# A change to a kernel

A Trainium2 kernel in raw Bass. Each change is traced through the code before it is run; then its result is given, and at the end why.

## The inputs

From the reference program:

~~~python
kernel_name = 'mk_gnn_resnorm_d2_gnn_r8_998bb6'
~~~

The reference program's inputs, by name, type and shape:

~~~text
x: float32 [6250, 256]
src: int32 [106250]
dst: int32 [106250]
L0_gnn_gamma: float32 [256]
L0_gnn_beta: float32 [256]
L0_gnn_W_l: float32 [256, 256]
L0_gnn_b_l: float32 [256]
L0_gnn_W_r: float32 [256, 256]
L1_gnn_W1l: float32 [256, 256]
L1_gnn_b1l: float32 [256]
L1_gnn_W1r: float32 [256, 256]
L1_gnn_W2l: float32 [256, 256]
L1_gnn_b2l: float32 [256]
L1_gnn_W2r: float32 [256, 256]
L1_gnn_W3l: float32 [256, 256]
L1_gnn_b3l: float32 [256]
L1_gnn_W3r: float32 [256, 256]
~~~

## The kernel

This version passes the check below. Parts that the changes do not touch are left out, as marked.

~~~python
from contextlib import ExitStack
import concourse.bass as bass
from concourse import mybir
P = 128
NODES = 6250
D = 256
EDGES = 106250
NT = -(-NODES // P)
NPAD = NT * P
ET = -(-EDGES // P)
EPAD = ET * P
KH = D // P
LAYERS = 4
# ... lines 14 to 21 left out
GP = 112
GC = NG // GP
# ... lines 24 to 27 left out
CHUNK_WIDTH = [P] + [P // 2] * (CH - 1)
CHUNK_BASE = [0] + [min(max(j * P * NODES // EDGES - P // 4, 0), P // 2) for j in range(1, CH)]
KW = GD * NT
PT = 7
# ... lines 32 to 38 left out
AX_X = mybir.AxisListType.X
F16 = mybir.dt.float16
F32 = mybir.dt.float32
I32 = mybir.dt.int32
U32 = mybir.dt.uint32
class Mem:
    def __init__(self, nc, ctx):
        self.nc, self.ctx = nc, ctx
    def sb(self, name, shape, dt=F32):
        return self.ctx.enter_context(self.nc.sbuf_tensor(name, shape, dt))
    def ps(self, name, shape, dt=F32):
        return self.ctx.enter_context(self.nc.psum_tensor(name, shape, dt))
    def sem(self, name):
        return self.ctx.enter_context(self.nc.semaphore(name))
class Shared:
    def __init__(self, mem):
        self.ident = mem.sb("ident", [P, P])
        self.ident16 = mem.sb("ident16", [P, P], F16)
        self.ones = mem.sb("ones", [P, P])
        self.eps = mem.sb("eps", [P, 1])
        self.iota = mem.sb("iota", [P, KW], F16)
        self.vec = mem.sb("vec", [P, 6, D])
        self.key_t = mem.sb("key_t", [P, GW * GP], F16)
        self.lo_t = mem.sb("lo_t", [P, GW * GP], F16)
        self.chunk_src = mem.sb("chunk_src", [P, CC * GP], I32)
# ... lines 64 to 70 stand in the diff
    plan_t = mem.sb("w_plan", [GP, 4, CC])
    first_dst = mem.sb("w_first_dst", [GP, GC])
    row_f = mem.sb("w_row_f", [GP, GC + CC])
    row_i = mem.sb("w_row_i", [GP, GC + CC], I32)
# ... lines 75 to 87 left out
    lo = mem.sb("w_lo", [GP, GC, P])
# ... lines 89 to 91 left out
    ps_t = [mem.ps(f"w_ps{i}", [P, 512]) for i in range(8)]
    made = mem.sem("w_made")
    heads_in = mem.sem("w_heads_in")
    params_in = mem.sem("w_params_in")
# ... lines 96 to 106 left out
    turned = mem.sem("w_turned")
    total_ready = mem.sem("w_total_ready")
# ... lines 109 to 114 stand in the diff
             for i in range(0, n, PER)]
    assert len(BANKS) <= 8
    def wide(columns, n=GC):
        return columns.unsqueeze(2).to_broadcast([GP, n, P])
    with nc.Block() as block:
        @block.sync
        def _(sp):
# ... lines 122 to 130 stand in the diff
                           allow_small_or_imprecise_dtypes=True).then_inc(made, 1)
            nc.gpsimd.memset(sh.ident[:], 0.0).then_inc(made, 1)
            nc.gpsimd.iota(sh.iota[:], pattern=[[1, KW]], base=0, channel_multiplier=0,
                           allow_small_or_imprecise_dtypes=True).then_inc(made, 1)
            nc.gpsimd.memset(sh.ones[:], 1.0).then_inc(made, 1)
            nc.gpsimd.memset(sh.eps[:], EPS).then_inc(made, 1)
# ... lines 137 to 159 left out
        def _(act):
            for c in range(GC + CC):
# ... lines 162 to 174 stand in the diff
                    last = nc.tensor.transpose(ps_t[b][:, c * GP:(c + 1) * GP], source[:, i + c, :],
                                               sh.ident[0:GP, 0:GP])
                last.then_inc(turned, 1)
            pe.wait_ge(total_ready, 1)
            pe.wait_ge(copied, 1)
            nc.tensor.matmul(ps_t[0][0:1, 0:2], sh.ones[0:GP, 0:1], total[:], start=True, stop=True).then_inc(total_done, 1)
        @block.vector
        def _(dve):
            steps = [0]
            def link(ins):
# ... lines 185 to 190 stand in the diff
            for c in range(GC + CC):
                first = first_dst[:, c:c + 1] if c < GC else plan_t[:, 0, c - GC:c - GC + 1]
# ... lines 193 to 195 left out
                                        ALU.is_lt).then_inc(compared, 1)
            dve.wait_ge(ranked, GC + CC)
# ... lines 198 to 203 stand in the diff
            link(nc.vector.scalar_tensor_tensor(out=start_f[:], in0=row_f[:, 0:GC], scalar=float(P), in1=in_row[:],
# ... lines 205 to 210 stand in the diff
            nc.vector.tensor_tensor(chunk_dst[:], pairs[:, :, :, 1], wide(plan_t[:, 2, :], CC),
                                    ALU.subtract).then_inc(chunks_ready, 1)
# ... lines 213 to 219 left out
            link(nc.vector.tensor_scalar(low_bits[:], pairs[:, :, :, 0], P - 1, None, ALU.bitwise_and))
            nc.vector.tensor_copy(lo[:], low_bits[:]).then_inc(lo_ready, 1)
            nc.vector.tensor_scalar(bits[:], pairs[:, :, :, 0], 7, None, ALU.logical_shift_right).then_inc(v, 1)
            steps[0] += 1
# ... lines 224 to 229 stand in the diff
            whole, rest = DT * P // GD // GP, DT * P // GD % GP
            flat = sh.deg[:].rearrange("p c j -> p (c j)")
            link(nc.vector.tensor_reduce(strips_deg[:, 0:1], flat[:, 0:GD * whole], AX_X, ALU.add))
            link(nc.vector.memset(strips_deg[:, 1:2], 0.0))
            link(nc.vector.tensor_reduce(strips_deg[0:rest, 1:2], flat[0:rest, GD * whole:GD * (whole + 1)], AX_X,
                                         ALU.add))
            link(nc.vector.tensor_tensor(total[:, 1:2], total[:, 1:2], strips_deg[:, 0:1], ALU.add))
            link(nc.vector.tensor_tensor(total[:, 1:2], total[:, 1:2], strips_deg[:, 1:2], ALU.add))
            nc.vector.tensor_reduce(total[:, 0:1], flat, AX_X, ALU.add).then_inc(total_ready, 1)
# ... lines 239 to 246 stand in the diff
    agg_dram = nc.dram_tensor("g_agg", (NPAD, D + 1), F32, kind="Internal").ap()
    earlier = mem.sb("g_earlier", [P, P])
    zero = mem.sb("g_zero", [P, D + 1])
    pair = mem.sb("g_pair", [P, 2], I32)
# ... lines 251 to 254 left out
    before = mem.sb("g_before", [P, P])
# ... lines 256 to 267 left out
    stats = mem.sb("g_stats", [P, 6])
    mv = mem.sb("g_mv", [P, 2])
# ... lines 270 to 294 left out
    NODE_STEPS = [11, 4, 4, 11]
# ... lines 296 to 301 left out
    def gpsimd(pool):
# ... lines 303 to 310 left out
        for layer in range(LAYERS):
# ... lines 312 to 314 left out
            with pool.Fori(0, ET) as t:
# ... lines 316 to 322 left out
                pool.indirect_dma_start(
                    out=old[:], out_offset=None, in_=agg_dram,
                    in_offset=bass.IndirectOffsetOnAxis(ap=pair[:, 1:2].bitcast(U32), axis=0),
                    bounds_check=NPAD - 1, oob_is_err=False).then_inc(old_in, 16)
# ... lines 327 to 329 left out
                pool.indirect_dma_start(
                    out=agg_dram, out_offset=bass.IndirectOffsetOnAxis(ap=put_idx[:].bitcast(U32), axis=0),
                    in_=new[:], in_offset=None,
                    bounds_check=NPAD - 1, oob_is_err=False).then_inc(put_out, 16)
# ... lines 334 to 339 stand in the diff
            sp.dma_start(rows(h_dram[0], i), y[:]).then_inc(node_out, 16)
# ... lines 341 to 343 left out
        sp.dma_start(rows(h_dram[0], NT - 1), y[:]).then_inc(node_out, 16)
# ... lines 345 to 374 left out
    def vector(dve):
        def norm(source, at, roots):
            nc.vector.bn_stats(stats[:], source).then_inc(v, 1)
            dve.wait_ge(v, at + 1)
            nc.vector.memset(spare[:], 0.0)
            nc.vector.bn_aggr(mv[:], stats[:]).then_inc(v, 1)
            dve.wait_ge(v, at + 2)
            nc.vector.tensor_scalar_add(col[:, 0:1], mv[:, 1:2], EPS).then_inc(v, 1)
            dve.wait_ge(root, roots)
            nc.vector.reciprocal(col[:, 2:3], col[:, 1:2]).then_inc(v, 1)
            dve.wait_ge(v, at + 4)
            return nc.vector.tensor_scalar(z[:] if source is not y[:] else y[:], source, mv[:, 0:1],
# ... lines 387 to 392 stand in the diff
            norm(h_t[:], at, i + 1).then_inc(v, 1)
            dve.wait_ge(v, at + 5)
            nc.vector.tensor_tensor(z[:], z[:], vec[:, 4, :], ALU.mult).then_inc(v, 1)
            dve.wait_ge(v, at + 6)
            nc.vector.tensor_tensor(z[:], z[:], vec[:, 5, :], ALU.add).then_inc(v, 1)
# ... lines 398 to 400 left out
        for layer in range(LAYERS):
# ... lines 402 to 423 left out
            with dve.Fori(0, NT) as i:
                steps = NODE_STEPS[layer]
# ... lines 426 to 439 left out
                else:
# ... lines 441 to 451 left out
                    nc.vector.reciprocal(col[:, 2:3], col[:, 1:2]).then_inc(v, 1)
                    dve.wait_ge(v, at + 9)
                    nc.vector.tensor_scalar(y[:], z[:], mv[:, 0:1], col[:, 2:3], ALU.subtract,
                                            ALU.mult).then_inc(v, 1)
# ... lines 456 to 458 left out
            if layer == 0:
# ... lines 460 to 466 stand in the diff
                at = t * EDGE_STEPS + v_at_edges(layer)
                pe.wait_ge(v, at + 2)
                nc.tensor.transpose(ps_dst[:], dst_wide[:], ident[:]).then_inc(turned_dst, 1)
# ... lines 470 to 472 left out
            with pe.Fori(0, NT) as i:
                pe.wait_ge(v, i * NODE_STEPS[layer] + v_at_nodes(layer) + 3)
                for k in range(KH):
                    nc.tensor.transpose(ps_turn[:, 0, k, :], mean_t[:, k * P:(k + 1) * P], ident[:])
                    last = nc.tensor.transpose(ps_turn[:, 1, k, :], h_t[:, k * P:(k + 1) * P], ident[:])
                last.then_inc(turn_done, 1)
                pe.wait_ge(ready, 1 + i * 2 + 2 * NT * layer + 1)
                for side in range(2):
                    for k in range(KH):
                        last = nc.tensor.matmul(ps_out[:], turned[:, side, k, :], w[:, layer, side, k, :],
# ... lines 483 to 485 left out
class Strip:
    def __init__(self, layer, half, odd):
        self.layer, self.half, self.odd = layer, half, odd
        self.s = 2 * half + odd
        self.q = layer * NS + self.s
        self.slot = (layer * NS + odd) % 2
        self.index = 0 if self.is_strip(0) else 3 * self.s - 1
    def is_strip(self, s):
        return isinstance(self.s, int) and self.s == s
# ... lines 495 to 515 left out
    strip = Strip(0, (tile - DT + 1) // 2, (tile - DT + 1) % 2) if tile >= DT else Strip(0, tile // 4, tile // 2 % 2)
# ... lines 517 to 519 left out
def for_strips(eng, layer, body):
    body(Strip(layer, 0, 0))
    body(Strip(layer, 0, 1))
    with eng.Fori(0, (NS - 3) // 2) as k:
# ... lines 524 to 533 stand in the diff
    return range(SG * h // NT, SG * (h + 1) // NT)
TURN_AT, ROOT_AT, PROJECT_AT, Y_AT, SQRT_AT, APART = 0, 2, 5, 7, 12, 14
CHUNKS_END, GATHER_OUT_AT = NT - 3, NT - 2
# ... lines 537 to 552 stand in the diff
        self.w = sb("f_w", [P, 2, 2, KH, D])
        self.sums_t = sb("f_sums_t", [P, KH, SW])
        self.sums_g = sb("f_sums_g", [P, KH, P])
        self.msg = sb("f_msg", [P, CH, 2 * D], F16)
        self.hot_dst = sb("f_hot_dst", [P, HD, P], F16)
        self.idx = sb("f_idx", [P, 2, CH], I32)
        self.pace = sb("f_pace", [P, 2])
# ... lines 560 to 603 stand in the diff
        self.a_out = [sem(f"f_a_out{b}") for b in range(2)]
# ... lines 605 to 611 stand in the diff
        self.dst_hot = sem("f_dst_hot")
# ... lines 613 to 619 stand in the diff
        self.y_part = sem("f_y_part")
# ... lines 621 to 623 left out
        self.stat_done = sem("f_stat_done")
        self.var_done = sem("f_var_done")
        self.dev_done = sem("f_dev_done")
        self.rstd_done = sem("f_rstd_done")
# ... lines 628 to 631 left out
    def tensor(self, pe):
        nc, sh = self.nc, self.sh
# ... lines 634 to 641 left out
        def turn(strip, u):
            i = strip.tile(u)
            for k in range(KH):
                for part in range(2):
                    last = nc.tensor.matmul(self.ps_root[:, k, :],
# ... lines 647 to 649 left out
        def project(strip, u):
# ... lines 651 to 663 left out
            for k in range(KH):
                last = nc.tensor.matmul(self.ps_proj[:, 1, :], self.root_t[:, k, :],
                                        self.w[:, strip.layer % 2, 1, k, :], start=(k == 0), stop=(k == KH - 1))
            last.then_inc(self.proj_done, 1)
        def add_chunk(strip, j):
# ... lines 669 to 674 left out
            for k in range(KH):
                for part in range(2):
                    last = nc.tensor.matmul(
# ... lines 678 to 682 left out
        def body(strip, dense=True):
# ... lines 684 to 686 left out
            for h in range(NT):
# ... lines 688 to 697 left out
                if dense:
                    if h == 0:
                        wait(pe, self.agg_out, strip.q)
                        if layer == 0:
                            pe.wait_ge(self.a_built, (SG // 2) * (strip.s + 1))
                        else:
# ... lines 704 to 711 stand in the diff
                                self.ps_agg[:, k, 0:width], self.hp[:, layer % 2, h, part, k * P:(k + 1) * P],
                                self.a_sb[:, b, h, 0:width], start=(h == 0 and part == 0),
                                stop=(h == NT - 1 and part == 1))
                    if h == NT - 1:
                        last.then_inc(self.agg_done, 1)
# ... lines 717 to 720 left out
                        project(done, u)
# ... lines 722 to 732 stand in the diff
            for_strips(pe, layer, body)
        body(Strip(LAYERS, 0, 0), dense=False)
    def scalar(self, act):
        nc, sh = self.nc, self.sh
        def keep(strip, j):
            if j == 0:
                wait(act, self.agg_done, strip.s - 1)
                wait(act, self.a_out[strip.slot], 16 * strip.half)
# ... lines 741 to 744 left out
        def body(strip, dense=True):
            done = strip.before()
            for h in range(NT):
                if done and h == 0:
                    act.wait_ge(self.agg_done, done.q + 1)
                    wait(act, self.proj_done, done.layer * NT + done.index)
                    nc.scalar.activation(self.sums_t[:], self.ps_agg[:, :, 0:SW],
                                         ACT.Copy).then_inc(self.agg_out, 1)
                for u in done.parts if done else ():
                    n = done.done_before(u)
                    if at(h, ROOT_AT, done, u):
                        act.wait_ge(self.turned, n + 1)
                        wait(act, self.proj_done, n)
# ... lines 758 to 764 stand in the diff
                        if g % 2:
                            keep(strip.next(), g // 2)
                if dense and h == GATHER_OUT_AT and not strip.is_strip(0):
                    tiles = strip.layer * (NS - 1) + strip.s
                    act.wait_ge(self.chunk_done, CH * tiles)
                    if done:
# ... lines 771 to 779 stand in the diff
            for_strips(act, layer, body)
        body(Strip(LAYERS, 0, 0), dense=False)
    def gpsimd(self, pool):
        nc, sh = self.nc, self.sh
        def gather(strip):
# ... lines 785 to 788 left out
            for r in range(CH // CS):
# ... lines 790 to 793 left out
                nc.gpsimd.tensor_tensor(self.pace[:, 0:1], self.pace[:, 1:2], self.pace[:, 1:2],
                                        ALU.add).then_inc(self.paced, 1)
# ... lines 796 to 800 left out
        def body(strip):
# ... lines 802 to 812 stand in the diff
    def vector(self, dve):
        nc, sh, vec = self.nc, self.sh, self.sh.vec
        steps = [0]
        def link(ins):
            steps[0] += 1
            ins.then_inc(self.prep, 1)
            dve.wait_ge(self.prep, steps[0])
# ... lines 820 to 832 left out
        def finish(done, u):
            layer, n, i = done.layer, done.done_before(u), done.tile(u)
            norm = layer in NORM_LAYERS
            m = NORM_LAYERS[layer] * NT + done.order(u) if norm else None
            y, z = self.y[:], self.res[:, u, :]
            if layer < LAYERS - 1:
                hi, lo = (self.hp[:, (layer + 1) % 2, bass.ds(i, 1), part, :].rearrange("p a d -> p (a d)")
# ... lines 840 to 848 left out
            def own():
                dve.wait_ge(self.y_part, n + 1)
                nc.vector.scalar_tensor_tensor(out=y, in0=self.ps_proj[:, 1, :],
                                               scalar=self.c_root[:, layer:layer + 1], in1=y, op0=ALU.mult,
                                               op1=ALU.add).then_inc(self.y_done, 1)
            def residual():
                dve.wait_ge(self.res_in[u], 16 * (NORM_LAYERS[layer] * PER_PART[u] + done.turn(u) + 1))
                dve.wait_ge(self.y_done, n + 1)
# ... lines 857 to 873 stand in the diff
                    dve.wait_ge(self.z_done, m + 1)
                    nc.vector.tensor_scalar(hi, z, self.scale[:, 1:2], None, ALU.mult).then_inc(self.hi_done, 1)
                else:
                    dve.wait_ge(self.y_done, n + 1)
                    nc.vector.tensor_scalar_max(hi, y, 0.0).then_inc(self.hi_done, 1)
            def second_part():
                dve.wait_ge(self.hi_done, n + 1)
                source, factor, op = (z, self.scale[:, 1:2], ALU.mult) if norm else (y, 0.0, ALU.max)
                nc.vector.scalar_tensor_tensor(out=lo, in0=source, scalar=factor, in1=hi, op0=op,
                                               op1=ALU.subtract).then_inc(self.piece_done, 1)
            steps = [neighbours, own]
# ... lines 885 to 889 left out
        def body(strip, dense=True):
            done = strip.before()
            steps = {u: finish(done, u) for u in done.parts} if done else {}
            pending = []
            for h in range(NT):
# ... lines 895 to 903 left out
                for u in done.parts if done else ():
# ... lines 905 to 965 stand in the diff
        for layer in range(LAYERS):
            link(nc.vector.tensor_scalar(self.c_sum[:, layer, :], self.deg_n[:], self.c_root[:, layer:layer + 1], None,
                                         ALU.mult))
# ... lines 969 to 972 left out
        body(Strip(LAYERS, 0, 0), dense=False)
    def sync(self, sp):
# ... lines 975 to 990 left out
        def body(strip, dense=True):
# ... lines 992 to 1000 left out
            if done and done.layer in NORM_LAYERS:
                norm = NORM_LAYERS[done.layer]
# ... lines 1003 to 1009 left out
            for u in done.parts if done else ():
                if done.layer in NORM_LAYERS:
                    sp.wait_ge(self.z_done, norm * NT + done.order(u) + 1)
                    sp.dma_start(rows(target, done.tile(u)), self.res[:, u, :]).then_inc(self.z_out[u], 16)
                if done.layer < LAYERS - 1:
                    sp.wait_ge(self.piece_done, done.done_before(u) + 1)
                    sp.dma_start(rows(self.h_dram[done.layer + 1], done.tile(u)),
                                 self.hp[:, (done.layer + 1) % 2, bass.ds(done.tile(u), 1)].rearrange(
# ... lines 1018 to 1043 stand in the diff
                for u in range(3):
                    sp.wait_ge(self.z_out[u], 16 * PER_PART[u])
            for_strips(sp, layer, body)
        body(Strip(LAYERS, 0, 0), dense=False)
        for u in range(3):
            sp.wait_ge(self.z_out[u], 2 * 16 * PER_PART[u])
def build(nc, x, heads, edges, dst_rows, plan, weights, vectors, out):
    with ExitStack() as ctx:
# ... lines 1052 to 1061 stand in the diff
            dense = pe.value_load(sh.dense[:], min_val=0, max_val=1)
            with pe.If(dense):
                fast.tensor(pe)
# ... lines 1065 to 1094 left out
def kernel(**inputs):
# ... lines 1096 to 1105 left out
    vec = np.stack([np.asarray(inputs[n]) for n in
# ... lines 1107 to 1111 left out
    plan = np.stack([tile_dst, j, tile_dst + np.array(CHUNK_BASE)[j], np.array(CHUNK_WIDTH)[j]], axis=1)
# ... lines 1113 to 1128 left out
~~~

## The check

Each version is built for the chip and then run in the instruction-level simulator with its race detector on. The run must end, and the outputs must be finite and agree with the reference within bounds. A version can fail by a data race, a semaphore race, a deadlock, NaN or inf, wrong values, a read of memory that it has not written, or a refusal by the build. The simulator fills memory that was never written with NaN and refuses most reads of bytes that still belong to an earlier tile.

## Change 1, to the kernel above

~~~diff
--- before.py
+++ after.py
@@ -64,7 +64,139 @@
         self.chunk_dst = mem.sb("chunk_dst", [P, CC * GP])
         self.deg = mem.sb("deg", [GP, GC, GD])
         self.dense = mem.sb("dense", [1, 1], I32)
-def find_windows(nc, mem, sh, heads, edges, dst_rows, plan, vectors):
+def wait(eng, sem, value):
+    if isinstance(value, int) and value <= 0:
+        return
+    eng.wait_ge(sem, value)
+class Features:
+    def __init__(self, nc, mem, part, shared, x, weights):
+        self.nc, self.sh, self.x, self.weights = nc, shared, x, weights
+        sb, sem = mem.sb, mem.sem
+        self.h_dram = [nc.dram_tensor(f"h_dram{i}", (NPAD, 2 * D), F16, kind="Internal").ap()
+                       for i in range(LAYERS)]
+        self.hp = sb("hp", [P, 2, NT, 2, D], F16)
+        self.scale = sb("scale", [P, LAYERS])
+        self.c_root = sb("c_root", [P, LAYERS])
+        self.h_out = sem("h_out")
+        sb, sem, ps = part.sb, part.sem, part.ps
+        self.unscale = sb("p_unscale", [P, LAYERS])
+        self.after = sb("p_after", [P, LAYERS])
+        self.bound = sb("p_bound", [P, LAYERS])
+        self.vec_abs = sb("p_vec_abs", [P, 6 * D])
+        self.vec_max = sb("p_vec_max", [P, 6])
+        self.row_max = sb("p_row_max", [P, 2])
+        self.stats = sb("p_stats", [P, PT, 6])
+        self.mv = sb("p_mv", [P, PT, 2])
+        self.dev = sb("p_dev", [P, PT])
+        self.rstd = sb("p_rstd", [P, PT])
+        self.shift = sb("p_shift", [P, PT])
+        work = self.hp[:, 1].rearrange("p t c d -> p (t c d)").bitcast(F32)
+        n = PT * D
+        self.x_tiles = [work[:, b * n:(b + 1) * n].rearrange("p (t d) -> p t d", t=PT) for b in range(2)]
+        self.x_norm = [work[:, (2 + b) * n:(3 + b) * n].rearrange("p (t d) -> p t d", t=PT) for b in range(2)]
+        self.w_abs = work[:, 4 * n:4 * n + 8 * D]
+        self.x_in = [sem(f"p_x_in{b}") for b in range(2)]
+        self.bound_in = sem("p_bound_in")
+        self.steps_done = sem("p_steps_done")
+        self.abs_done = sem("p_abs_done")
+        self.rows_done = sem("p_rows_done")
+        self.x_var = sem("p_x_var")
+        self.x_dev = sem("p_x_dev")
+        self.x_shift = sem("p_x_shift")
+        self.x_normed = sem("p_x_normed")
+        self.x_pieces = sem("p_x_pieces")
+        self.steps = 0
+    def link(self, dve, ins):
+        self.steps += 1
+        ins.then_inc(self.steps_done, 1)
+        dve.wait_ge(self.steps_done, self.steps)
+    def load_weights(self, sp):
+        sp.dma_start(self.w_abs, self.weights[:, 1:3].rearrange("p l s k d -> p (l s k d)")).then_inc(self.bound_in, 16)
+    def load(self, sp, it):
+        wait(sp, self.x_normed, it - 1)
+        sp.dma_start(self.x_tiles[it % 2], self.x[it * PT * P:(it + 1) * PT * P, :].rearrange(
+            "(t p) d -> p t d", p=P)).then_inc(self.x_in[it % 2], 16)
+    def store(self, sp, it):
+        sp.wait_ge(self.x_pieces, it + 1)
+        sp.dma_start(self.h_dram[0][it * PT * P:(it + 1) * PT * P, :].rearrange("(t p) d -> p t d", p=P),
+                     self.hp[:, 0, it * PT:(it + 1) * PT].rearrange("p t c d -> p t (c d)")
+                     ).then_inc(self.h_out, 16)
+    def sum_rows(self, pe, bank):
+        pe.wait_ge(self.abs_done, 1)
+        for j in range(8):
+            last = self.nc.tensor.matmul(bank[:, (j // 4) * D:(j // 4 + 1) * D], self.sh.ones[:],
+                                         self.w_abs[:, j * D:(j + 1) * D], start=(j % 4 == 0), stop=(j % 4 == 3))
+        last.then_inc(self.rows_done, 1)
+    def magnitudes(self, dve):
+        nc, vec = self.nc, self.sh.vec
+        dve.wait_ge(self.bound_in, 16)
+        nc.vector.tensor_scalar(self.w_abs.bitcast(I32), self.w_abs.bitcast(I32), 0x7FFFFFFF, None,
+                                ALU.bitwise_and).then_inc(self.abs_done, 1)
+        self.link(dve, nc.vector.tensor_scalar(
+            self.vec_abs[:].bitcast(I32), vec[:].rearrange("p v d -> p (v d)").bitcast(I32), 0x7FFFFFFF, None,
+            ALU.bitwise_and))
+        self.link(dve, nc.vector.tensor_reduce(self.vec_max[:], self.vec_abs[:].rearrange("p (v d) -> p v d", v=6),
+                                               AX_X, ALU.max))
+    def scales(self, dve, bank):
+        nc, vec, top = self.nc, self.sh.vec, float(D) ** 0.5
+        def link(ins):
+            self.link(dve, ins)
+        dve.wait_ge(self.rows_done, 1)
+        link(nc.vector.tensor_reduce(self.row_max[:], bank[:].rearrange("p (l d) -> p l d", l=2), AX_X, ALU.max))
+        link(nc.vector.scalar_tensor_tensor(out=self.bound[:, 0:1], in0=self.vec_max[:, 4:5], scalar=top,
+                                            in1=self.vec_max[:, 5:6], op0=ALU.mult, op1=ALU.add))
+        link(nc.vector.memset(self.bound[:, 1:2], top))
+        link(nc.vector.scalar_tensor_tensor(out=self.bound[:, 2:3], in0=self.row_max[:, 0:1], scalar=top,
+                                            in1=self.vec_max[:, 1:2], op0=ALU.mult, op1=ALU.add))
+        link(nc.vector.scalar_tensor_tensor(out=self.bound[:, 3:4], in0=self.row_max[:, 1:2],
+                                            scalar=self.bound[:, 2:3], in1=self.vec_max[:, 2:3], op0=ALU.mult,
+                                            op1=ALU.add))
+        link(nc.vector.tensor_scalar_max(self.bound[:], self.bound[:], 1e-20))
+        link(nc.vector.tensor_scalar(self.bound[:].bitcast(I32), self.bound[:].bitcast(I32), 0x7F800000, None,
+                                     ALU.bitwise_and))
+        link(nc.vector.tensor_scalar_mul(self.unscale[:], self.bound[:], 2.0 ** -14))
+        link(nc.vector.reciprocal(self.scale[:], self.unscale[:]))
+        link(nc.vector.memset(self.after[:], 1.0))
+        link(nc.vector.tensor_copy(self.after[:, 1:3], self.scale[:, 2:4]))
+        link(nc.vector.tensor_tensor(self.c_root[:], self.unscale[:], self.after[:], ALU.mult))
+        for row, factor in ((1, self.after[:, 1:2]), (2, self.after[:, 2:3]), (4, self.scale[:, 0:1]),
+                            (5, self.scale[:, 0:1])):
+            link(nc.vector.tensor_scalar(vec[:, row, :], vec[:, row, :], factor, None, ALU.mult))
+    def measure(self, dve, it):
+        xt = self.x_tiles[it % 2]
+        dve.wait_ge(self.x_in[it % 2], 16 * (it // 2 + 1))
+        for t in range(PT):
+            last = self.nc.vector.bn_stats(self.stats[:, t, :], xt[:, t, :])
+        self.link(dve, last)
+        wait(dve, self.x_normed, it)
+        for t in range(PT):
+            last = self.nc.vector.bn_aggr(self.mv[:, t, :], self.stats[:, t, :])
+        last.then_inc(self.x_var, 1)
+    def deviations(self, act, it):
+        act.wait_ge(self.x_var, it + 1)
+        self.nc.scalar.activation(self.dev[:], self.mv[:, :, 1], ACT.Sqrt, bias=self.sh.eps[:]).then_inc(self.x_dev, 1)
+    def factors(self, dve, it):
+        dve.wait_ge(self.x_dev, it + 1)
+        self.link(dve, self.nc.vector.reciprocal(self.rstd[:], self.dev[:]))
+        self.nc.vector.scalar_tensor_tensor(out=self.shift[:], in0=self.mv[:, :, 0], scalar=-1.0, in1=self.rstd[:],
+                                            op0=ALU.mult, op1=ALU.mult).then_inc(self.x_shift, 1)
+    def norm(self, act, it):
+        act.wait_ge(self.x_shift, it + 1)
+        wait(act, self.x_pieces, it - 1)
+        for t in range(PT):
+            last = self.nc.scalar.activation(self.x_norm[it % 2][:, t, :], self.x_tiles[it % 2][:, t, :],
+                                             ACT.Identity, bias=self.shift[:, t:t + 1], scale=self.rstd[:, t:t + 1])
+        last.then_inc(self.x_normed, 1)
+    def pieces(self, dve, it):
+        nc, vec, xn = self.nc, self.sh.vec, self.x_norm[it % 2]
+        hi, lo = (self.hp[:, 0, it * PT:(it + 1) * PT, part, :] for part in range(2))
+        dve.wait_ge(self.x_normed, it + 1)
+        self.link(dve, nc.vector.tensor_tensor(xn, xn, vec[:, 4:5, :].to_broadcast([P, PT, D]), ALU.mult))
+        self.link(dve, nc.vector.tensor_tensor(xn, xn, vec[:, 5:6, :].to_broadcast([P, PT, D]), ALU.add))
+        self.link(dve, nc.vector.tensor_scalar_max(hi, xn, 0.0))
+        nc.vector.scalar_tensor_tensor(out=lo, in0=xn, scalar=0.0, in1=hi, op0=ALU.max,
+                                       op1=ALU.subtract).then_inc(self.x_pieces, 1)
+def find_windows(nc, mem, sh, feat, heads, edges, dst_rows, plan, vectors):
     heads_i = mem.sb("w_heads_i", [GP, ET], I32)
     heads_f = mem.sb("w_heads_f", [GP, ET])
     below = mem.sb("w_below", [GP, 2, ET])
@@ -109,6 +241,8 @@
     total_done = mem.sem("w_total_done")
     copied = mem.sem("w_copied")
     PER = 4
+    BATCHES = NT // PT
+    FIRST, SECOND = 2, 2
     TURNS = ((chunks_ready, chunk_src, CC, sh.chunk_src), (chunks_ready, chunk_dst, CC, sh.chunk_dst),
              (lo_ready, lo, GW, sh.lo_t), (key_ready, key, GW, sh.key_t))
     BANKS = [(ready, source, i, min(PER, n - i), target) for ready, source, n, target in TURNS
@@ -122,9 +256,15 @@
             sp.dma_start(heads_i[:], heads).then_inc(heads_in, 16)
             sp.dma_start(plan_t[:].rearrange("p a c -> p (a c)"), plan.rearrange("p a c -> p (a c)")
                          ).then_inc(heads_in, 16)
+            feat.load_weights(sp)
             sp.dma_start(sh.vec[:].rearrange("p v d -> p (v d)"),
                          vectors.rearrange("p v d -> p (v d)")).then_inc(params_in, 16)
-            sp.wait_ge(params_in, 16)
+            for it in range(BATCHES):
+                feat.load(sp, it)
+                if it >= 2:
+                    feat.store(sp, it - 2)
+            feat.store(sp, BATCHES - 2)
+            feat.store(sp, BATCHES - 1)
         @block.gpsimd
         def _(pool):
             nc.gpsimd.iota(first_dst[:], pattern=[[GD * GP, GC]], base=0, channel_multiplier=GD,
@@ -162,13 +302,20 @@
                 act.wait_ge(compared, c + 1)
                 nc.scalar.activation(below[:, c % 2, :], below[:, c % 2, :], ACT.Copy,
                                      accum_out=row_f[:, c:c + 1]).then_inc(ranked, 1)
+            for it in range(FIRST + SECOND):
+                feat.deviations(act, it)
+                feat.norm(act, it)
             for b, (_, _, i, n, target) in enumerate(BANKS):
                 act.wait_ge(turned, b + 1)
                 nc.scalar.activation(target[:, i * GP:(i + n) * GP], ps_t[b][:, 0:n * GP],
                                      ACT.Copy).then_inc(copied, 1)
+            for it in range(FIRST + SECOND, BATCHES):
+                feat.deviations(act, it)
+                feat.norm(act, it)
         @block.tensor
         def _(pe):
             pe.wait_ge(made, 7)
+            feat.sum_rows(pe, ps_t[7])
             for b, (ready, source, i, n, _) in enumerate(BANKS):
                 pe.wait_ge(ready, 1)
                 for c in range(n):
@@ -185,6 +332,14 @@
                 steps[0] += 1
                 ins.then_inc(v, 1)
                 dve.wait_ge(v, steps[0])
+            def batches(start, end):
+                for it in range(start, end + 1):
+                    if it < end:
+                        feat.measure(dve, it)
+                    if it > start:
+                        feat.pieces(dve, it - 1)
+                    if it < end:
+                        feat.factors(dve, it)
             dve.wait_ge(heads_in, 32)
             link(nc.vector.tensor_copy(heads_f[:], heads_i[:]))
             dve.wait_ge(made, 1)
@@ -198,6 +353,9 @@
             link(nc.vector.tensor_scalar(row_f[:], row_f[:], -1.0, 0.0, ALU.add, ALU.max))
             link(nc.vector.tensor_tensor(row_f[:, GC:GC + CC], row_f[:, GC:GC + CC], plan_t[:, 1, :], ALU.add))
             nc.vector.tensor_copy(row_i[:], row_f[:]).then_inc(rows_ready, 1)
+            feat.magnitudes(dve)
+            feat.scales(dve, ps_t[7])
+            batches(0, FIRST)
             dve.wait_ge(rows_in, 16 * GC)
             link(nc.vector.tensor_tensor(rel[:], row_dst[:], wide(first_dst[:]), ALU.is_lt))
             link(nc.vector.tensor_reduce(in_row[:], rel[:], AX_X, ALU.add))
@@ -205,6 +363,7 @@
                                                 op0=ALU.mult, op1=ALU.add))
             link(nc.vector.tensor_scalar(start_f[:], start_f[:], float(EPAD - P), 2.0, ALU.min, ALU.mult))
             nc.vector.tensor_copy(start_i[:], start_f[:]).then_inc(starts_ready, 1)
+            batches(FIRST, FIRST + SECOND)
             dve.wait_ge(chunks_in, 16 * CC)
             pairs = chunk[:].rearrange("p c (e t) -> p c e t", t=2)
             link(nc.vector.tensor_copy(chunk_src[:], pairs[:, :, :, 0]))
@@ -224,6 +383,7 @@
             link(nc.vector.tensor_tensor(rel[:], pairs[:, :, :, 1], wide(first_dst[:]), ALU.subtract))
             nc.vector.scalar_tensor_tensor(out=key[:], in0=rel[:], scalar=float(NT), in1=bits[:], op0=ALU.mult,
                                            op1=ALU.add).then_inc(key_ready, 1)
+            batches(FIRST + SECOND, BATCHES)
             for j in range(GD):
                 link(nc.vector.tensor_scalar(row_dst[:].bitcast(F32), rel[:], float(j), None, ALU.is_equal))
                 link(nc.vector.tensor_reduce(sh.deg[:, :, j], row_dst[:].bitcast(F32), AX_X, ALU.add))
@@ -239,8 +399,9 @@
             dve.wait_ge(total_done, 1)
             link(nc.vector.tensor_scalar(both[:], ps_t[0][0:1, 0:2], float(EPAD), None, ALU.is_equal))
             link(nc.vector.tensor_tensor(sh.dense[:], both[:, 0:1], both[:, 1:2], ALU.mult))
-def general(nc, mem, shared, x, edges, weights, out):
-    ident, vec = shared.ident, shared.vec
+def general(nc, mem, shared, x, edges, weights, vectors, out):
+    ident = shared.ident
+    vec = mem.sb("g_vec", [P, 6, D])
     w = mem.sb("g_w", [P, LAYERS, 2, KH, D])
     w_in = mem.sem("g_w_in")
     h_dram = [nc.dram_tensor(f"g_h{i}", (NPAD, D), F32, kind="Internal").ap() for i in range(LAYERS)]
@@ -334,6 +495,7 @@
     def sync(sp):
         sp.dma_start(w[:].rearrange("p l s k d -> p (l s k d)"),
                      weights.rearrange("p l s k d -> p (l s k d)")).then_inc(w_in, 16)
+        sp.dma_start(vec[:].rearrange("p v d -> p (v d)"), vectors.rearrange("p v d -> p (v d)")).then_inc(w_in, 16)
         sp.dma_start(h_t[:], rows(x, 0)).then_inc(node_in, 16)
         with sp.Fori(0, NT - 1) as i:
             sp.wait_ge(v, i * PREP_STEPS + 1 + PREP_STEPS)
@@ -387,6 +549,7 @@
                                            col[:, 2:3], ALU.subtract, ALU.mult)
         nc.vector.memset(msg[:, D:D + 1], 1.0)
         nc.vector.memset(zero[:], 0.0).then_inc(v, 1)
+        dve.wait_ge(w_in, 32)
         with dve.Fori(0, NT) as i:
             at = i * PREP_STEPS + 1
             dve.wait_ge(node_in, 16 * i + 16)
@@ -460,7 +623,7 @@
                 roots += NT
     def tensor(pe):
         pe.wait_ge(ready, 1)
-        pe.wait_ge(w_in, 16)
+        pe.wait_ge(w_in, 32)
         for layer in range(LAYERS):
             first = ET * layer
             with pe.Fori(0, ET) as t:
@@ -524,10 +687,6 @@
         body(Strip(layer, k + 1, 0))
         body(Strip(layer, k + 1, 1))
     body(Strip(layer, (NS - 1) // 2, 0))
-def wait(eng, sem, value):
-    if isinstance(value, int) and value <= 0:
-        return
-    eng.wait_ge(sem, value)
 def chunk_at(h):
     return range(-(-h * CH // CHUNKS_END), min(CH, -(-(h + 1) * CH // CHUNKS_END)))
 def groups_at(h):
@@ -537,16 +696,15 @@
 LEAD = 3
 NORM_LAYERS = {0: 0, LAYERS - 1: 1}
 class Fast:
-    def __init__(self, nc, mem, shared, x, weights, out):
+    def __init__(self, nc, mem, shared, features, x, weights, out):
         self.nc, self.mem, self.x, self.weights, self.out = nc, mem, x, weights, out
         self.sh = shared
         self.a_dram = nc.dram_tensor("f_a_dram", (NS, P, NT * SW), F16, kind="Internal").ap()
         self.x1_dram = nc.dram_tensor("f_x1_dram", (NPAD, D), F32, kind="Internal").ap()
-        self.h_dram = [nc.dram_tensor(f"f_h_dram{i}", (NPAD, 2 * D), F16, kind="Internal").ap()
-                       for i in range(LAYERS)]
+        self.h_dram, self.hp, self.scale, self.c_root = features.h_dram, features.hp, features.scale, features.c_root
+        self.h_out = features.h_out
         self.deg_dram = nc.dram_tensor("f_deg_dram", (NPAD,), F32, kind="Internal").ap()
         sb, ps, sem = mem.sb, mem.ps, mem.sem
-        self.hp = sb("f_hp", [P, 2, NT, 2, D], F16)
         self.a_sb = sb("f_a", [P, 2, NT, SW], F16)
         self.hot_key = sb("f_hot_key", [P, HOTS, KW], F16)
         self.hot_lo = sb("f_hot_lo", [P, HOTS, P], F16)
@@ -560,44 +718,22 @@
         self.root_t = sb("f_root_t", [P, KH, P])
         self.y = sb("f_y", [P, D])
         self.res = sb("f_res", [P, 3, D])
-        self.stats = sb("f_stats", [P, PT, 6])
-        self.mv = sb("f_mv", [P, PT, 2])
-        self.dev = sb("f_dev", [P, PT])
-        self.rstd = sb("f_rstd", [P, PT])
+        self.stats = sb("f_stats", [P, 6])
+        self.mv = sb("f_mv", [P, 2])
+        self.dev = sb("f_dev", [P, 1])
+        self.rstd = sb("f_rstd", [P, 1])
         self.carry = sb("f_carry", [P, 1])
         self.deg_n = sb("f_deg_n", [P, NT])
         self.rdeg = sb("f_rdeg", [P, NT])
         self.c_sum = sb("f_c_sum", [P, LAYERS, NT])
-        self.c_root = sb("f_c_root", [P, LAYERS])
-        self.scale = sb("f_scale", [P, LAYERS])
-        self.unscale = sb("f_unscale", [P, LAYERS])
-        self.after = sb("f_after", [P, LAYERS])
-        self.bound = sb("f_bound", [P, LAYERS])
-        self.vec_max = sb("f_vec_max", [P, 6])
-        self.row_max = sb("f_row_max", [P, 2])
-        work = self.hp[:, 1].rearrange("p t c d -> p (t c d)").bitcast(F32)
-        n = PT * D
-        self.x_tiles = [work[:, b * n:(b + 1) * n].rearrange("p (t d) -> p t d", t=PT) for b in range(2)]
-        self.x_norm = [work[:, (2 + b) * n:(3 + b) * n].rearrange("p (t d) -> p t d", t=PT) for b in range(2)]
-        self.w_abs = work[:, 4 * n:4 * n + 8 * D]
-        self.vec_abs = work[:, 4 * n + 8 * D:4 * n + 14 * D]
         self.ps_agg = ps("f_ps_agg", [P, KH, 512])
         self.ps_gather = ps("f_ps_gather", [P, KH, 512])
         self.ps_build = [ps(f"f_ps_build{b}", [P, 512]) for b in range(2)]
         self.ps_proj = ps("f_ps_proj", [P, 2, D])
         self.ps_root = ps("f_ps_root", [P, KH, P])
-        self.x_in = [sem(f"f_x_in{b}") for b in range(2)]
         self.deg_out = sem("f_deg_out")
         self.deg_in = sem("f_deg_in")
         self.prep = sem("f_prep")
-        self.abs_done = sem("f_abs_done")
-        self.rows_done = sem("f_rows_done")
-        self.x_var = sem("f_x_var")
-        self.x_dev = sem("f_x_dev")
-        self.x_scaled = sem("f_x_scaled")
-        self.x_shifted = sem("f_x_shifted")
-        self.x_read = sem("f_x_read")
-        self.x_pieces = sem("f_x_pieces")
         self.hot_done = sem("f_hot_done")
         self.counted = sem("f_counted")
         self.a_built = sem("f_a_built")
@@ -605,7 +741,6 @@
         self.a_in = [sem(f"f_a_in{b}") for b in range(2)]
         self.agg_done = sem("f_agg_done")
         self.agg_out = sem("f_agg_out")
-        self.h_out = sem("f_h_out")
         self.idx_ready = sem("f_idx_ready")
         self.paced = sem("f_paced")
         self.msg_in = [sem(f"f_msg_in{i}") for i in range(CH)]
@@ -613,7 +748,6 @@
         self.chunk_done = sem("f_chunk_done")
         self.gather_out = sem("f_gather_out")
         self.w_in = sem("f_w_in")
-        self.bound_in = sem("f_bound_in")
         self.turned = sem("f_turned")
         self.root_out = sem("f_root_out")
         self.proj_done = sem("f_proj_done")
@@ -704,8 +838,6 @@
                             pe.wait_ge(self.a_in[b], 16 * (strip.uses((layer - 1) * NS) + 1))
                     if strip.is_strip(0) and layer:
                         pe.wait_ge(self.piece_done, (layer - 1) * NT + finished_at(h))
-                    elif strip.is_strip(0):
-                        pe.wait_ge(self.x_pieces, h // PT + 1)
                     for k in range(KH):
                         for part in range(2):
                             last = nc.tensor.matmul(
@@ -722,11 +854,6 @@
                 if dense and layer == 0 and not strip.is_strip(NS - 1):
                     for g in groups_at(h):
                         count(strip.next(), g)
-        pe.wait_ge(self.abs_done, 1)
-        for j in range(8):
-            last = nc.tensor.matmul(self.ps_proj[:, j // 4, :], sh.ones[:], self.w_abs[:, j * D:(j + 1) * D],
-                                    start=(j % 4 == 0), stop=(j % 4 == 3))
-        last.then_inc(self.rows_done, 1)
         for g in range(SG):
             count(Strip(0, 0, 0), g)
         for layer in range(LAYERS):
@@ -758,7 +885,7 @@
                         nc.scalar.activation(self.root_t[:], self.ps_root[:], ACT.Copy).then_inc(self.root_out, 1)
                     if at(h, SQRT_AT, done, u) and done.layer in NORM_LAYERS:
                         act.wait_ge(self.var_done, NORM_LAYERS[done.layer] * NT + done.order(u) + 1)
-                        nc.scalar.activation(self.dev[:, 0:1], self.mv[:, 0, 1:2], ACT.Sqrt,
+                        nc.scalar.activation(self.dev[:], self.mv[:, 1:2], ACT.Sqrt,
                                              bias=sh.eps[:]).then_inc(self.dev_done, 1)
                 if dense and strip.layer == 0 and not strip.is_strip(NS - 1):
                     for g in groups_at(h):
@@ -771,9 +898,6 @@
                         act.wait_ge(self.proj_done, done.layer * NT + done.index + len(done.parts))
                     nc.scalar.activation(self.sums_g[:], self.ps_gather[:, :, 0:P],
                                          ACT.Copy).then_inc(self.gather_out, 1)
-        for it in range(NT // PT):
-            act.wait_ge(self.x_var, it + 1)
-            nc.scalar.activation(self.dev[:], self.mv[:, :, 1], ACT.Sqrt, bias=sh.eps[:]).then_inc(self.x_dev, 1)
         for j in range(SG // 2):
             keep(Strip(0, 0, 0), j)
         for layer in range(LAYERS):
@@ -802,11 +926,6 @@
             if not strip.is_strip(0):
                 gather(strip)
         nc.gpsimd.memset(self.pace[:], 0.0).then_inc(self.paced, 1)
-        for it in range(NT // PT):
-            xn = self.x_norm[it % 2]
-            pool.wait_ge(self.x_scaled, it + 1)
-            nc.gpsimd.tensor_tensor(xn, xn, sh.vec[:, 5:6, :].to_broadcast([P, PT, D]),
-                                    ALU.add).then_inc(self.x_shifted, 1)
         for layer in range(LAYERS):
             pool.wait_ge(self.h_out, 16 * (NT // PT + NT * layer))
             for_strips(pool, layer, body)
@@ -857,17 +976,17 @@
                 nc.vector.tensor_tensor(y, y, z, ALU.add).then_inc(self.res_done, 1)
             def statistics():
                 dve.wait_ge(self.res_done, m + 1)
-                nc.vector.bn_stats(self.stats[:, 0, :], y).then_inc(self.stat_done, 1)
+                nc.vector.bn_stats(self.stats[:], y).then_inc(self.stat_done, 1)
             def variance():
                 dve.wait_ge(self.stat_done, m + 1)
                 nc.vector.memset(self.carry[:], 0.0)
-                nc.vector.bn_aggr(self.mv[:, 0, :], self.stats[:, 0, :]).then_inc(self.var_done, 1)
+                nc.vector.bn_aggr(self.mv[:], self.stats[:]).then_inc(self.var_done, 1)
             def deviation():
                 dve.wait_ge(self.dev_done, m + 1)
-                nc.vector.reciprocal(self.rstd[:, 0:1], self.dev[:, 0:1]).then_inc(self.rstd_done, 1)
+                nc.vector.reciprocal(self.rstd[:], self.dev[:]).then_inc(self.rstd_done, 1)
             def normed():
                 dve.wait_ge(self.rstd_done, m + 1)
-                nc.vector.tensor_scalar(z, y, self.mv[:, 0, 0:1], self.rstd[:, 0:1], ALU.subtract,
+                nc.vector.tensor_scalar(z, y, self.mv[:, 0:1], self.rstd[:], ALU.subtract,
                                         ALU.mult).then_inc(self.z_done, 1)
             def first_part():
                 if norm:
@@ -905,61 +1024,6 @@
                     step = h - Y_AT - APART * done.parts.index(u)
                     if 0 <= step < len(steps[u]) and steps[u][step]:
                         steps[u][step]()
-        top = float(D) ** 0.5
-        dve.wait_ge(self.bound_in, 16)
-        nc.vector.tensor_scalar(self.w_abs.bitcast(I32), self.w_abs.bitcast(I32), 0x7FFFFFFF, None,
-                                ALU.bitwise_and).then_inc(self.abs_done, 1)
-        link(nc.vector.tensor_scalar(self.vec_abs.bitcast(I32), vec[:].rearrange("p v d -> p (v d)").bitcast(I32),
-                                     0x7FFFFFFF, None, ALU.bitwise_and))
-        link(nc.vector.tensor_reduce(self.vec_max[:], self.vec_abs.rearrange("p (v d) -> p v d", v=6), AX_X, ALU.max))
-        dve.wait_ge(self.rows_done, 1)
-        link(nc.vector.tensor_reduce(self.row_max[:], self.ps_proj[:], AX_X, ALU.max))
-        link(nc.vector.scalar_tensor_tensor(out=self.bound[:, 0:1], in0=self.vec_max[:, 4:5], scalar=top,
-                                            in1=self.vec_max[:, 5:6], op0=ALU.mult, op1=ALU.add))
-        link(nc.vector.memset(self.bound[:, 1:2], top))
-        link(nc.vector.scalar_tensor_tensor(out=self.bound[:, 2:3], in0=self.row_max[:, 0:1], scalar=top,
-                                            in1=self.vec_max[:, 1:2], op0=ALU.mult, op1=ALU.add))
-        link(nc.vector.scalar_tensor_tensor(out=self.bound[:, 3:4], in0=self.row_max[:, 1:2],
-                                            scalar=self.bound[:, 2:3], in1=self.vec_max[:, 2:3], op0=ALU.mult,
-                                            op1=ALU.add))
-        link(nc.vector.tensor_scalar_max(self.bound[:], self.bound[:], 1e-20))
-        link(nc.vector.tensor_scalar(self.bound[:].bitcast(I32), self.bound[:].bitcast(I32), 0x7F800000, None,
-                                     ALU.bitwise_and))
-        link(nc.vector.tensor_scalar_mul(self.unscale[:], self.bound[:], 2.0 ** -14))
-        link(nc.vector.reciprocal(self.scale[:], self.unscale[:]))
-        link(nc.vector.memset(self.after[:], 1.0))
-        link(nc.vector.tensor_copy(self.after[:, 1:3], self.scale[:, 2:4]))
-        link(nc.vector.tensor_tensor(self.c_root[:], self.unscale[:], self.after[:], ALU.mult))
-        for row, factor in ((1, self.after[:, 1:2]), (2, self.after[:, 2:3]), (4, self.scale[:, 0:1]),
-                            (5, self.scale[:, 0:1])):
-            link(nc.vector.tensor_scalar(vec[:, row, :], vec[:, row, :], factor, None, ALU.mult))
-        def pieces(it):
-            xn = self.x_norm[it % 2]
-            hi, lo = (self.hp[:, 0, it * PT:(it + 1) * PT, part, :] for part in range(2))
-            dve.wait_ge(self.x_shifted, it + 1)
-            link(nc.vector.tensor_scalar_max(hi, xn, 0.0))
-            nc.vector.scalar_tensor_tensor(out=lo, in0=xn, scalar=0.0, in1=hi, op0=ALU.max,
-                                           op1=ALU.subtract).then_inc(self.x_pieces, 1)
-        for it in range(NT // PT):
-            xt, xn = self.x_tiles[it % 2], self.x_norm[it % 2]
-            dve.wait_ge(self.x_in[it % 2], 16 * (it // 2 + 1))
-            for t in range(PT):
-                last = nc.vector.bn_stats(self.stats[:, t, :], xt[:, t, :])
-            link(last)
-            for t in range(PT):
-                last = nc.vector.bn_aggr(self.mv[:, t, :], self.stats[:, t, :])
-            last.then_inc(self.x_var, 1)
-            if it:
-                pieces(it - 1)
-            dve.wait_ge(self.x_dev, it + 1)
-            link(nc.vector.reciprocal(self.rstd[:], self.dev[:]))
-            for t in range(PT):
-                last = nc.vector.tensor_scalar(xn[:, t, :], xt[:, t, :], self.mv[:, t, 0:1], self.rstd[:, t:t + 1],
-                                               ALU.subtract, ALU.mult)
-            last.then_inc(self.x_read, 1)
-            dve.wait_ge(self.x_read, it + 1)
-            nc.vector.tensor_tensor(xn, xn, vec[:, 4:5, :].to_broadcast([P, PT, D]), ALU.mult).then_inc(self.x_scaled, 1)
-        pieces(NT // PT - 1)
         dve.wait_ge(self.deg_in, 16)
         link(nc.vector.tensor_scalar_max(self.rdeg[:], self.deg_n[:], 1.0))
         link(nc.vector.reciprocal(self.deg_n[:], self.rdeg[:]))
@@ -1018,26 +1082,12 @@
                                      "p a c d -> p (a c d)")).then_inc(self.h_out, 16)
             if dense and layer == 0 and not strip.is_strip(NS - 1):
                 store_a(strip.next())
-        def store_x(it):
-            sp.wait_ge(self.x_pieces, it + 1)
-            sp.dma_start(self.h_dram[0][it * PT * P:(it + 1) * PT * P, :].rearrange("(t p) d -> p t d", p=P),
-                         self.hp[:, 0, it * PT:(it + 1) * PT].rearrange("p t c d -> p t (c d)")
-                         ).then_inc(self.h_out, 16)
-        sp.dma_start(self.w_abs, self.weights[:, 1:3].rearrange("p l s k d -> p (l s k d)")).then_inc(self.bound_in, 16)
         load_w(0)
         sp.dma_start(self.deg_dram.rearrange("(c p j) -> p c j", c=GC, p=GP),
                      self.sh.deg[:]).then_inc(self.deg_out, 16)
-        for it in range(NT // PT):
-            wait(sp, self.x_read, it - 1)
-            sp.dma_start(self.x_tiles[it % 2], self.x[it * PT * P:(it + 1) * PT * P, :].rearrange(
-                "(t p) d -> p t d", p=P)).then_inc(self.x_in[it % 2], 16)
-            if it == 1:
-                sp.wait_ge(self.deg_out, 16)
-                with nc.allow_non_contiguous_dma(reason="one degree per partition and node tile"):
-                    sp.dma_start(self.deg_n[:], self.deg_dram.rearrange("(t p) -> p t", p=P)).then_inc(self.deg_in, 16)
-            if it:
-                store_x(it - 1)
-        store_x(NT // PT - 1)
+        sp.wait_ge(self.deg_out, 16)
+        with nc.allow_non_contiguous_dma(reason="one degree per partition and node tile"):
+            sp.dma_start(self.deg_n[:], self.deg_dram.rearrange("(t p) -> p t", p=P)).then_inc(self.deg_in, 16)
         store_a(Strip(0, 0, 0))
         for layer in range(LAYERS):
             if layer == LAYERS - 1:
@@ -1052,10 +1102,11 @@
         mem = Mem(nc, ctx)
         sh = Shared(mem)
         with ExitStack() as part:
-            find_windows(nc, Mem(nc, part), sh, heads, edges, dst_rows, plan, vectors)
+            features = Features(nc, mem, Mem(nc, part), sh, x, weights)
+            find_windows(nc, Mem(nc, part), sh, features, heads, edges, dst_rows, plan, vectors)
         with ExitStack() as part:
-            other = general(nc, Mem(nc, part), sh, x, edges, weights, out)
-        fast = Fast(nc, mem, sh, x, weights, out)
+            other = general(nc, Mem(nc, part), sh, x, edges, weights, vectors, out)
+        fast = Fast(nc, mem, sh, features, x, weights, out)
         block = ctx.enter_context(nc.Block())
         @block.tensor
         def _(pe):
~~~

### Trace

1. The hunks, in order.
 - `wait` moves up, and a new class `Features` is added. It owns `hp`, `scale`, `c_root`, `h_out` and `h_dram`, plus `p_` scratch and semaphores. It takes over the x normalisation and the scale computation.
 - `find_windows` gains `feat`, `BATCHES = NT // PT`, `FIRST` and `SECOND`.
 - The sync block gains `feat.load_weights`, then loads and stores after the `vec` DMA. It loses `sp.wait_ge(params_in, 16)`.
 - The scalar block gains `deviations` and `norm` around the bank copies. The tensor block gains `sum_rows` on `ps_t[7]`.
 - The vector block gains `magnitudes`, `scales` and three `batches` calls.
 - `general` gets its own `g_vec`, and its `w_in` target becomes 32.
 - `Fast` borrows the features' buffers, shrinks its statistics tiles and loses the x preparation on every engine. The degree DMA loses its `it == 1` position.
 - `build` creates `Features` first, with a part that ends with `find_windows`.

2. Scratch layout. `n = 7*256 = 1792`. Two x tiles and two norm tiles take 7168 floats of `hp[:, 1]`, and `w_abs` ends at 7168+2048 = 9216. The half holds 49*512*2/4 = 12544 floats, so all of it fits without overlap. `vec_abs` now has its own 6144 bytes. `hp` is 100352 bytes per partition and lives beside the window tiles. A full total cannot be formed from the printed lines.

3. Batch schedule: could the engines wait on each other? BATCHES = 7.
 - The first `batches(0, 2)` runs measure 0, factors 0, measure 1, pieces 0, factors 1, pieces 1.
 - ACT runs deviations and norm for 0 to 3. Norm 2 needs `x_pieces` 1 and norm 3 needs 2, both supplied by the first batches call. Deviations 2 waits for `x_var` 3, which comes after `starts_ready` in the second call.
 - Measure 2 waits `x_normed` 2, reached after norms 0 and 1.
 - The third call covers 4 to 6, after `key_ready`. ACT meanwhile needs `turned` for each bank, which PE gives from ready signals DVE has already raised. ACT then reaches deviations 4.
 - SP load 2 waits `x_normed` 1, and store 0 waits `x_pieces` 1. Load 6 waits 5 and store 4 follows, then stores 5 and 6 wait 6 and 7. No cycle shows in the printed lines.

4. Reuse of the small tiles.
 - `mv` is rewritten in measure `it` after `x_normed` reaches `it`. By then ACT has finished norm `it-1`, and with it the earlier Sqrt.
 - `rstd` and `shift` are rewritten only after that same wait.
 - `dev` is rewritten by ACT after `x_var`, which follows DVE's linked reciprocal.
 - `x_norm[it % 2]` is overwritten once `x_pieces` is `it-1`, so pieces `it-2` has finished.
 - The x tile is reloaded after norm `it-2`, and its statistics were read before that. These are closed.

5. Bank 7. `sum_rows` writes columns 0 to 255 with four matmuls, then 256 to 511, each group starting with `start`. The second start clears bits only after the first group is complete, and the Trainium skill's PSUM page says data stay. DVE reads after `rows_done`. A later transpose into bank 7, if BANKS has eight entries, waits for a ready signal DVE raises after `scales`, since the earliest is `chunks_ready`. No collision arises.

6. `eps` is read by ACT in `deviations`. Does anything order its memset? PE waits `made` 7 before `sum_rows`, DVE waits `rows_done`, and `x_var` comes later still. The chain covers `ones` and `eps` alike, provided the seven increments include them, as the printed memsets show.

7. `sh.vec` now has readers inside this block. Who orders its arrival?
 - The writer is `sp.dma_start(sh.vec[:]..., vectors...).then_inc(params_in, 16)`.
 - Before the change the only printed wait was `sp.wait_ge(params_in, 16)`. It held SP inside the block, and the block's end protected `Fast` and `general`. That line is removed.
 - The first new reader is in `magnitudes`: after `dve.wait_ge(self.bound_in, 16)`, a `tensor_scalar` reads `vec[:]` into `vec_abs`.
 - `bound_in` counts only the weights DMA to `w_abs`, which is issued before the `vec` DMA.

8. Can another wait stand in for `params_in`?
 - DVE's earlier printed waits are `heads_in` 32, `made`, the linked `v` steps and `ranked`. `heads_in` covers `heads_i` and `plan_t` only, and `ranked` comes from ACT working on `below`.
 - After `magnitudes`, `rows_done` depends on `made` 7 and on `abs_done`, hence on `ones` and `w_abs`, not on `vec`. `x_in` belongs to the x loads, issued on SP behind the `vec` DMA.
 - The Trainium skill's DMA page states that completion is not FIFO per issuing engine and that the ordering a kernel author has is the transfer's own completion semaphore. So `bound_in` at full count says nothing of `vec`, and `x_in` is first waited for in `measure`, after the accesses in `magnitudes` and `scales`.
 - The left-out DVE lines before `magnitudes` sit in the compare loop (193 to 195), which works on `below`. The hunk around `magnitudes` shows no `params_in`.

9. What that means on the machine: 6144 bytes per partition of `sh.vec` are written by a DMA and read by DVE with no path between the two. `scales` then also writes rows 1, 2, 4 and 5 of `vec` in place. That is an unordered write against the same DMA, which could overwrite scaled rows. With usual timing the data land well before DVE finishes the comparisons over 831 columns. Values would then look right, and a NaN from unwritten bytes is unlikely. The race exists on every schedule.

10. Remaining places. `general` loads its own `g_vec`. DVE waits `w_in` 32 before the node loop and PE waits 32, and two DMAs add 16 each, so 32 is the full total. `h_out` gets 7 stores of 16 in the sync block of `find_windows`, matching the `NT // PT` term of the pool's wait in `Fast`. The removed PE wait on `x_pieces` is covered because SP waits for 7 before the block ends. The degree load waits `deg_out` 16. The shrunken tiles are indexed consistently.

11. Weighing: batching, bank use and counts close. The one fault is the read and the in-place write of `sh.vec` in `magnitudes` and `scales` without `params_in`. A race detector should report it at the first read, ahead of any wrong number. The forecast is a data race between the `vectors` DMA and DVE.

Verdict before the run: it fails with a data race (chance of passing: 6 in 100).

### Result

The version failed with a data race.

~~~text
RaceCondition: Single-core race (core 0)
READ(vec) without proper synchronization with prior op WRITE(vec) that updates w_params_in to 16, but this READ only waited on w_params_in >= 0. The prior op is SDMA packets on HWDGE queue of SP (qSPDynamicHW) engines 0,1,2,3,4,5,6,7,8,9,10,11,12,13,14,15 (#3 on engine 0).
Prior Instruction I-55 :  SP DMACopy out=[dt.float32@vec_set:[[1536, 128], [1, 1536]]] in=[dt.float32@in_vectors_dram_set:[[1536, 128], [1, 1536]]] queue=qSPDynamicHW mode=Copy oob_is_err=True cce_op=AluOpType.bypass single_packet=False ant_dge_precooked=True  update:S[w_params_in]+=16
Current Instruction I-412 : DVE TensorScalarPtr out=[dt.int32@p_vec_abs_set:[[1536, 128], [1, 1536]]] in=[dt.int32@vec_set:[[1536, 128], [1, 1536]], 2147483647] op0=AluOpType.bitwise_and reverse0=False op1=AluOpType.bypass reverse1=False apply_transpose=False is_tensor_scalar_addr=False is_scalar_tensor_tensor=False is_tensor_tensor_scan=False negate_second_output=False  update:S[p_steps_done]++1
  Fi
~~~

## Trying a fix

Steps 7 to 9 found this fault. I-55 writes `vec` and raises `w_params_in` to 16; I-412, the DVE read into `p_vec_abs` in `magnitudes`, waited only for 0. DVE itself needs a wait for 16 before that read, which also orders the later in-place writes.

~~~diff
--- before.py
+++ after.py
@@ -354,4 +354,5 @@
             link(nc.vector.tensor_tensor(row_f[:, GC:GC + CC], row_f[:, GC:GC + CC], plan_t[:, 1, :], ALU.add))
             nc.vector.tensor_copy(row_i[:], row_f[:]).then_inc(rows_ready, 1)
+            dve.wait_ge(params_in, 16)
             feat.magnitudes(dve)
             feat.scales(dve, ps_t[7])
~~~

The `vectors` DMA is the only printed writer of `params_in`, so 16 means that all of `vec` has landed. SP issues it without waiting for DVE, so the new wait can close no cycle. It precedes the read in `magnitudes`, the scaling of four rows in `scales` and every use in `pieces`. `general` has its own `g_vec` and waits for 32. The remaining risk is a later fault that this first message hid, in the new batches or at the handover to `Fast`. Chance of passing: 88 in 100.

The patched version passed the check.

The pass confirms that the missing wait was the only fault the check found. The patched version was not run on a chip. The patch cures the fault: DVE now waits for the DMA that fills `vec` before its first use. It gives up only DVE's freedom to reach `magnitudes` before the load has landed; the batches and their overlap stay. The printed lines show no other place to mend.

## Why change 1 failed

The rule comes from the message and the Trainium skill's page on DMA: a consumer must be ordered after the DMA's completion; the DMA's own completion semaphore at its full count shows it, by the consumer's own wait or through an engine that has waited for it.

In the passing kernel `sp.wait_ge(params_in, 16)` held the block open, and the printed readers of `vec` stood in later blocks.

The results on a chip could be wrong too: DVE may read bytes not yet landed, or the DMA may overwrite scaled rows. The earlier DVE work makes that unlikely in time but does not exclude it (not run).

The trace in hindsight. The forecast was right. Steps 7 and 8 decided it and hold. The recount agrees: 7 batches, 9216 of 12544 floats, 6144 bytes of `vec` per partition, `w_in` 32, seven stores. Step 6 rests partly on left-out `made` increments, and step 8 on left-out lines of the compare loop; the message settles the latter, since the read had not waited on the semaphore of the `vec` load. Step 9's view that values would look right is a guess, not run. The patched version's pass supports steps 3 to 6 in the simulator only.

To carry over. When a change moves readers of a DMA-loaded buffer into the block that loads it and drops a wait that held the block open, check that the reading engine waits on that DMA's own semaphore at full count, or on a signal raised after an engine has waited for it; a wait on an earlier DMA of the same queue does not serve.
